# A change to a kernel

A Trainium2 kernel in raw Bass. Each change is traced through the code before it is run; then its result is given, and at the end why.

## The inputs

From the reference program:

~~~python
kernel_name = 'mk_pixart_resid_d2_seqx_r8_bb6ec2'
~~~

The reference program's inputs, by name, type and shape:

~~~text
x: float32 [32, 64, 128]
cond_1024: float32 [32, 128]
ctx_1024: float32 [32, 64, 128]
L0_xcond_W_attn: float32 [64, 256]
L0_xcond_b_attn: float32 [64]
L0_xcond_W_comb: float32 [128, 256]
L0_xcond_b_comb: float32 [128]
L0_xcond_W_ih: float32 [128, 128]
L0_xcond_b_ih: float32 [128]
L0_xcond_W_hh: float32 [128, 128]
L0_xcond_b_hh: float32 [128]
L0_xcond_W_out: float32 [128, 128]
L0_xcond_b_out: float32 [128]
L0_ffn_router_w: float32 [64, 128]
L0_ffn_e_bias: float32 [64]
L0_ffn_Wg: float32 [64, 128, 64]
L0_ffn_Wu: float32 [64, 128, 64]
L0_ffn_Wd: float32 [64, 64, 128]
L0_ffn_SWg: float32 [128, 128]
L0_ffn_SWu: float32 [128, 128]
L0_ffn_SWd: float32 [128, 128]
L1_xcond_attn1_wq: float32 [128, 1024]
L1_xcond_attn1_wk: float32 [128, 1024]
L1_xcond_attn1_wv: float32 [128, 1024]
L1_xcond_attn1_wo: float32 [1024, 128]
L1_xcond_attn1_bo: float32 [128]
L1_xcond_attn2_wq: float32 [128, 1024]
L1_xcond_attn2_wk: float32 [128, 1024]
L1_xcond_attn2_wv: float32 [128, 1024]
L1_xcond_attn2_wo: float32 [1024, 128]
L1_xcond_attn2_bo: float32 [128]
L1_xcond_ff_w1: float32 [128, 1024]
L1_xcond_ff_b1: float32 [1024]
L1_xcond_ff_w2: float32 [512, 128]
L1_xcond_ff_b2: float32 [128]
L1_xcond_norm1_w: float32 [128, 256]
L1_xcond_norm1_b: float32 [256]
L1_xcond_norm2_w: float32 [128, 256]
L1_xcond_norm2_b: float32 [256]
L1_xcond_norm3_w: float32 [128, 256]
L1_xcond_norm3_b: float32 [256]
L1_ffn_weight: float32 [128, 128]
L1_ffn_disha: float32 [64, 128]
~~~

## The kernel

This version passes the check below. Parts that the changes do not touch are left out, as marked.

~~~python
from contextlib import ExitStack
import concourse.bass as bass
from concourse import mybir
F32 = mybir.dt.float32
F16 = mybir.dt.float16
ALU = mybir.AluOpType
ACT = mybir.ActivationFunctionType
AX_X = mybir.AxisListType.X
P = 128
EPS = 1e-5
HALVES = ((0, 0), (0, 1), (1, 0))
SPLIT = 4097.0
WSCALE = 16.0
TAKEN = -3.0e38
IDLE_GAPS = 4
EXACT_OPS = 17
class Tally:
    def __init__(self, engine, sem, per):
        self.engine, self.sem, self.per = engine, sem, per
        self.base, self.n = 0, 0
    def resume(self, k):
        self.base = k * self.per
    def round(self, k):
        assert self.n in (0, self.per), (self.n, self.per)
        self.base, self.n = k * self.per, 0
    def end(self):
        assert self.n == self.per, (self.n, self.per)
    def mark(self, ins):
        ins.then_inc(self.sem, 1)
        self.n += 1
    def settle(self, ins):
        self.mark(ins)
        self.engine.wait_ge(self.sem, self.base + self.n)
def build(nc, ins, out):
    B, T, D = ins["x"].shape
    L = ins["ctx_1024"].shape[1]
    E, _, I = ins["L0_ffn_Wg"].shape
    TL = P // B
    NT = T // TL
    CH = 4
    TPC = NT // CH
    SPC = T // CH
    CT = SPC * B
    PAIRS = E // 2
    NPAIR = B // 2
    G = 8
    GE = E // G
    TOPG = 4
    DH = 64
    H = ins["L1_xcond_attn1_wq"].shape[1] // DH
    HP = H // 2
    FC = ins["L1_xcond_ff_w2"].shape[0] // P
    assert D == P and L == 64 and I == 64 and CT == 512 and H == 16 and TPC == 4
    ctx = ExitStack()
    with ctx:
        def sb(name, shape, dt=F32):
            return ctx.enter_context(nc.sbuf_tensor(name, shape, dt))
        def sem(name):
            return ctx.enter_context(nc.semaphore(name))
# ... lines 60 to 93 left out
        M = [sb(f"M{a}", [P, 2, H, P], F16) for a in range(2)]
        wv = sb("wv", [P, 2, 2, H * DH], F16)
        wo = [sb(f"wo{a}", [P, HP, P]) for a in range(2)]
        bo_row = [sb(f"bo_row{a}", [1, P]) for a in range(2)]
# ... lines 98 to 135 left out
        def xn2_half(m, x):
            return xn2_halves[:, bass.ds(m * 2 * CT + x * CT, CT)]
        stats = sb("stats", [P, TPC, 6])
        mv = sb("mv", [P, TPC, 2])
# ... lines 140 to 163 left out
        def feed(x, big, x3, xn, xnT, few, banks):
            t = {"th": big[:, 0:FC * CT].rearrange("p (c n) -> p c n", n=CT),
                 "hid": big[:, FC * CT:].rearrange("p (c n) -> p c n", n=CT), "x3": x3, "xn": xn, "xnT": xnT}
            t["stats"], t["mv"], t["rstd"] = (few[:, a:b] for a, b in ((0, 6 * TPC), (6 * TPC, 8 * TPC), (8 * TPC, 9 * TPC)))
            t["stats"] = t["stats"].rearrange("p (t n) -> p t n", n=6)
            t["mv"] = t["mv"].rearrange("p (t n) -> p t n", n=2)
            t["down_bank"], t["norm_bank"], t["last_bank"] = banks
            return t
        def tiles(v):
            return v.rearrange("p (t d) -> p t d", d=P)
        few = sfc[:, :, :].rearrange("p n e -> p (n e)")
        G_copy = ex[:, 2, :]
        feeds = {"A": feed("A", wd_f, x1c, xn2c[:, :, :], xn2T, few[:, 0:9 * TPC], (6, 0, 3)),
                 "B": feed("B", wu_f, tiles(wg_f[:, 0:CT]), tiles(wg_f[:, CT:2 * CT]), wg_f[:, 2 * CT:3 * CT],
                           few[:, 9 * TPC:18 * TPC], (7, 1, 4))}
        def up_banks(u):
            return u % 3, 3 + u % 3
        SLOTS = 4
        landing = thcb[:, :, :, :].rearrange("p a b n -> p (a b) n")
        halves_of = [[wg[:, 4 * c:4 * c + 4, x, :] for x in range(2)] for c in range(8)]
        halves_of.append([swgu[:, :, x, :] for x in range(2)])
        halves_of += [[wu[:, 4 * c:4 * c + 4, x, :] for x in range(2)] for c in range(8)]
        SHARED = 8
        WEIGHTS = len(halves_of)
        def landed(eng, c):
            eng.wait_ge(s[f"landed{c % SLOTS}"], 16 * (c // SLOTS + 1 + (c % SLOTS == SHARED % SLOTS and c >= SHARED)))
        def landing_view(c):
            return landing[:, c % SLOTS, 0:2 * P if c == SHARED else CT].rearrange("p (n d) -> p n d", d=P)
        def stream(x, gv, pp, po):
            g16 = gv[:, 0:2048].bitcast(F16).rearrange("p (x b h q) -> p x b h q", x=2, b=2, q=64)
            t = {"G": g16, "V": gv[:, 2048:4096].rearrange("p (b h d) -> p b h d", b=2, d=P),
                 "Pm": pp[:, 0:1024].rearrange("p (b h k) -> p b h k", b=2, k=64),
                 "Pn": pp[:, 1024:2048].rearrange("p (b h k) -> p b h k", b=2, k=64),
                 "PT": po[:, 0:1024].rearrange("p (b r d) -> p b r d", b=2, d=P),
                 "OT": po[:, 1024:2048].rearrange("p (h b q) -> p h b q", b=2, q=64)}
            few = thcb[:, 0 if x == "A" else 1, :, :].rearrange("p a b -> p (a b)")
            for n, name in enumerate(("x2s", "ctx32", "xin", "r1", "nrm", "h32", "h", "c")):
                t[name] = few[:, n * P:(n + 1) * P]
            for name in ("h", "c"):
                t[name] = t[name].bitcast(F16).rearrange("p (x d) -> p x d", x=2)
            for name, n in (("st", 6), ("mv", 2), ("rstd", 1)):
                t[name] = sb(f"{x}_{name}_sb", [P, n])
            for name in ("amax", "asum"):
                t[name] = sb(f"{x}_{name}_sb", [P, 2, HP])
            t["norm_bank"], t["W_bank"] = (6, 0) if x == "A" else (2, 1)
            t["G_banks"] = (2, 3, 6, 7) if x == "A" else (2, 3, 4, 5)
            t["pool_G"] = 2 if x == "A" else None
            t["dve_G"] = 3 if x == "A" else 4
            t["pool_P"] = (0, 1) if x == "A" else (0,)
            return t
        enc_f = encC[:, :, :, :].rearrange("p x j d -> p (x j d)").bitcast(F32)
        streams = {"A": stream("A", wg_f, wd_f[:, 0:2048], wd_f[:, 2048:4096]),
                   "B": stream("B", wu_f, xnT, enc_f)}
        ps = ctx.enter_context(nc.psum_tensor("ps", [P, 8, 512], F32))
        s = {n: sem(n) for n in (
            "ident_ready", "consts_ready", "waited_apart", "pick_ready", "x_in", "rnn_w_in", "ctx_in", "moe_w_in", "weights_hi", "weights_lo",
            *(f"landed{i}" for i in range(4)), "att_w_in", "qk_in", "norm_in", "out_stored",
            "setup_ps", "setup_dve", "setup_act", "split_hi", "dve_setup", "den0_ready", "xn_ready", "pool_chain", "exact_ready",
            "xnc_ready", "logits_ready", "nmax_ready", "exp_ready", "diag_ready", "eT_ready", "eb_hi", "eb_lo",
            "comb_ps_ready", "comb_ready", "hn_ready", "h_ready", "rnn_dve",
            "wout_ps", "flags_ready", "cnt_ready", "stats_ready", "rstd_ready", "norm_ready", "tr_ready",
            "x1T_ready", "xn2_next_ready", "xn2T_ready", "router_ps", "ez_ready", "coef_ready", "coefT_ps", "coefT_ready",
            "pro_dve", "gu_ps", "cb_ps", "th_ready", "cb_ready", "gu_ready", "hid_ready", "y_ready", "x2_ready",
            "unit_dve",
            "vbd_zero", "wv_in", "wv_split",
            *(f"{x}_{y}" for x in "AB" for y in (
                "slices", "ctx_split", "x2_ps", "stats", "rstd", "norm", "nT_ps", "h32", "h_hi", "h_lo", "G_ps", "G_hi", "G_lo",
                "V_ps", "V_sb", "S_ps", "sub", "exp", "rsum", "P_pool", "PT_ps", "PT_sb", "O_ps", "O_dve", "O_act",
                "W_ps", "done", "dve", "pool")),
            "A_G_copy", "A_G_pool", "B_P_dve",
            "f_up", "f_gelu", "f_hid", "f_dve", "f_pool", "f_out",
            *(f"f_{x}_{y}" for x in "AB" for y in ("stats", "rstd", "norm", "nT", "hT", "down", "nT2", "n2", "last")))}
        def apart(eng):
            eng.sem_inc(s["waited_apart"], 1)
        def bank(i):
            return ps[:, i, :]
        def step_banks(k):
            return (7, 6, 5, 4) if first(k) else (6, 6, 6, 6)
        def first(k):
            return isinstance(k, int) and k == 0
        COMB, ET, HN = (slice(2 * L + i * B, 2 * L + (i + 1) * B) for i in range(3))
        groups = []
        def tr(in_):
            return ("t", in_)
        groups.append(("rnn_w_in", [(0, tr(raw_attn[:, 0:D])), (L, tr(raw_attn[:, 0:D])),
                                    (2 * L, tr(raw_attn[:, D:])), (3 * L, tr(raw_attn[:, D:]))],
                       w_attnT[:, :, :].rearrange("p a b -> p (a b)"), None))
        groups.append(("rnn_w_in", [(0, tr(raw_comb[:, 0:D])), (P, tr(raw_comb[:, D:])), (2 * P, tr(raw_ih[:, :])),
                                    (3 * P, tr(raw_hh[:, :]))], w_T[:, :, :].rearrange("p a b -> p (a b)"), None))
        groups.append(("rnn_w_in", [(0, tr(raw_out[:, :])), (P, tr(raw_ffn[:, :])), (2 * P, tr(raw_cond[:, :])),
                                    (2 * P + B, tr(raw_router[:, :]))], w_T2[:, :], None))
        for g in range(4):
            groups.append(("ctx_in", [(i * P, tr(ctx_tok[:, 4 * g + i, :])) for i in range(4)],
                           ctxT[:, g * 512:(g + 1) * 512], None))
        for g in range(4):
            groups.append(("none", [(i * P, ("m", ctxT[:, (4 * g + i) * P:(4 * g + i + 1) * P], w_T[:, 1, :]))
                                    for i in range(4)],
                           tuple(encC[:, x, 4 * g:4 * g + 4, :] for x in range(2)), 3 + g))
        for g in range(4):
            groups.append(("xn_ready", [(i * P, tr(xn[:, 4 * g + i, :])) for i in range(4)],
                           xnT[:, g * 512:(g + 1) * 512], None))
        N_RNN = len(groups)
        for w in range(4):
# ... lines 267 to 270 left out
        for a in range(2):
            for g in range(4):
                heads = range(8 * (g // 2) + g % 2, 8 * (g // 2) + 8, 2)
                groups.append(("none", [((h % 8 // 2) * P, ("m", big[64 * (h % 2):64 * (h % 2) + 64, 2 * a, h // 2, :],
                                                       big[64 * (h % 2):64 * (h % 2) + 64, 2 * a + 1, h // 2, :]))
                                        for h in heads],
                               tuple(M[a][:, x, heads[0]:heads[0] + 7:2, :] for x in range(2)), N_RNN + 8 - 1))
        n_norm = len(groups)
        groups.append(("norm_in", [(j * B, ("m", norm_w[:, j // 2, (j % 2) * P:(j % 2 + 1) * P], condT))
                                   for j in range(6)], ss[:, :, :].rearrange("p a b -> p (a b)"), 2))
        N_SETUP = len(groups)
        def splits(g):
            return isinstance(groups[g][2], tuple)
        setup_sem = ["setup_dve" if splits(g) or g >= N_RNN and g % 2 else "setup_act" for g in range(N_SETUP)]
        setup_count = [setup_sem[:g + 1].count(setup_sem[g]) for g in range(N_SETUP)]
        split_count = [sum(splits(i) for i in range(g + 1)) for g in range(N_SETUP)]
        def evacuated(eng, g):
            eng.wait_ge(s[setup_sem[g]], setup_count[g])
        def all_evacuated(eng, g):
            for name in ("setup_dve", "setup_act"):
                if name in setup_sem[:g + 1]:
                    eng.wait_ge(s[name], setup_sem[:g + 1].count(name))
        def setup_bank(g):
            return bank(g % 8 if g < N_RNN else (g - N_RNN) % 4)
        LATE = {2 * i: N_RNN + i for i in range(N_SETUP - N_RNN)}
        LATE_OUT = {gap + (gap % 4 == 0): g for gap, g in LATE.items()}
        SPLITS = {**{4 * c + 3: c for c in range(SHARED + 1)}, **{56 + i: SHARED + 1 + i for i in range(8)}}
        def width(items):
            last, what = items[-1]
            n = what[1].shape[0] if what[0] == "t" else what[2].shape[-1]
            return last + n
        def evac_split(dve, g):
            hi, lo = groups[g][2]
            src = setup_bank(g).rearrange("p (a b) -> p a b", b=P)
            dve.wait_ge(s["setup_ps"], g + 1)
            nc.vector.tensor_copy(hi, src).then_inc(s["split_hi"], 1)
            dve.wait_ge(s["split_hi"], split_count[g])
            nc.vector.tensor_tensor(lo, src, hi, ALU.subtract).then_inc(s[setup_sem[g]], 1)
        def evac(eng, copy, g):
            dst = groups[g][2]
            eng.wait_ge(s["setup_ps"], g + 1)
            copy(dst, setup_bank(g)[:, 0:width(groups[g][1])]).then_inc(s[setup_sem[g]], 1)
        GAPS = IDLE_GAPS * SPC
        STOPS = {40: 0, 44: 1, 48: 2, 52: 3, 56: "sum", 57: "count", 58: "keep", 60: "scales"}
        PRO = {0: "project", 1: "residual", 2: "stats", 5: "norm", 6: "x1T", 7: "xn2T", 9: "router",
               **{gap: ("route", i) for i, gap in enumerate(g for g in range(10, 26) if g % IDLE_GAPS)}, 26: "coefT"}
        UNITS = PAIRS + 1
        U0 = 28
        unit_gap = [U0 + 2 * min(n, PAIRS - 1) for n in range(UNITS)]
        END_GAP = unit_gap[-1] + 6
        def units_at(gap, m, tail, delay=0):
            return [(chunk, n) for chunk, g in ((tail, gap + GAPS), (m, gap)) if chunk is not None
                    for n in range(UNITS) if unit_gap[n] + delay == g]
        def others(m, n):
            if isinstance(m, int) and m == 0 and n < 2:
                return None
            return m * UNITS + n - (1 if n else 0)
        def stages(eng, stage):
            stage(0, None, None, True)
            stage(1, 0, None, True)
            with eng.Fori(0, CH - 2) as j:
                stage(j + 2, j + 1, j, True)
            stage(CH, CH - 1, CH - 2, False)
            stage(CH + 1, None, CH - 1, False)
        def gaps_of(m, tail):
            return range(GAPS if m is not None or tail is None else END_GAP - GAPS + 1)
        ROUNDS = NPAIR // 2
        def turns(eng, score, output):
            def cycle(cur, prev):
                score("B", prev, norm=("A", cur), ended=("A", prev))
                score("A", cur, soft=("B", prev))
                output("B", prev, soft=("A", cur))
                output("A", cur, norm=("B", cur), ended=("B", prev))
            def body(i, before):
                cycle((i, 0), before)
                cycle((i, 1), (i, 0))
            body(0, None)
            with eng.Fori(0, ROUNDS - 1) as j:
                body(j + 1, (j, 1))
            cycle(None, (ROUNDS - 1, 1))
        def number(c):
            return 2 * c[0] + c[1]
        block = ctx.enter_context(nc.Block())
        @block.sync
        def _(sp):
            xv = ins["x"].rearrange("b (n t) d -> t b n d", t=TL)
            for tl in range(TL):
                sp.dma_start(xtok[tl * B:(tl + 1) * B, :, :], xv[tl]).then_inc(s["x_in"], 16)
            for a in range(2):
                sp.dma_start(ctx_tok[a * L:(a + 1) * L, :, :],
                             ins["ctx_1024"].rearrange("(j a) l d -> a l j d", a=2)[a]).then_inc(s["ctx_in"], 16)
            for a in range(2):
                for j, w in enumerate(("wq", "wk")):
                    sp.dma_start(raw_qk[:, 2 * a + j, :], ins[f"L1_xcond_attn{a + 1}_{w}"]).then_inc(s["qk_in"], 16)
            for a in range(2):
                sp.dma_start(wv32[:, a, :], ins[f"L1_xcond_attn{a + 1}_wv"]).then_inc(s["wv_in"], 16)
            sp.dma_start(swd[:, :], ins["L0_ffn_SWd"]).then_inc(s["moe_w_in"], 16)
            evacuated(sp, 6)
            for c in range(WEIGHTS):
                if c >= SLOTS:
                    sp.wait_ge(s["weights_lo"], c - SLOTS + 1)
                if c == SHARED + 1:
                    all_evacuated(sp, N_SETUP - 1)
                place, arrived = landing_view(c), s[f"landed{c % SLOTS}"]
                if c == SHARED:
                    for n, name in enumerate(("L0_ffn_SWg", "L0_ffn_SWu")):
                        sp.dma_start(place[:, n, :], ins[name]).then_inc(arrived, 16)
                else:
                    w, c0 = ("L0_ffn_Wg", c) if c < SHARED else ("L0_ffn_Wu", c - SHARED - 1)
                    sp.dma_start(landing[:, c % SLOTS, :].rearrange("p (e i) -> p e i", i=I),
                                 ins[w].rearrange("e h i -> h e i")[:, 8 * c0:8 * c0 + 8, :]).then_inc(arrived, 16)
            for a in range(2):
                sp.dma_start(wd[a * I:(a + 1) * I, :, :],
                             ins["L0_ffn_Wd"].rearrange("(n a) i h -> a i n h", a=2)[a]).then_inc(s["moe_w_in"], 16)
            for a in range(2):
                for half in range(2):
                    view = ins[f"L1_xcond_attn{a + 1}_wo"].rearrange("(r A s d) n -> A s d r n", A=2, s=2, d=DH)
                    for t in range(2):
                        sp.dma_start(wo[a][half * DH:(half + 1) * DH, t::2, :], view[half, t])\
                          .then_inc(s["att_w_in"], 16)
                sp.dma_start(bo_row[a][:, :], ins[f"L1_xcond_attn{a + 1}_bo"].unsqueeze(0)).then_inc(s["att_w_in"], 16)
# ... lines 392 to 401 left out
        ATT_DMAS = 2 * (4 + 1) + 4
        RNN_DMAS = 15
        MOE_DMAS = 3
        NORM_DMAS = 6
        @block.gpsimd
        def _(pool):
            chain = [0]
            def settle(ins_):
                chain[0] += 1
                ins_.then_inc(s["pool_chain"], 1)
                pool.wait_ge(s["pool_chain"], chain[0])
# ... lines 413 to 443 left out
            def pool_chunk(k, c):
                c0 = c * TPC
                def tok(t):
                    return t[:, bass.ds(c0, TPC), :]
                def col(v):
                    return v[:, bass.ds(c0, TPC)].unsqueeze(2).broadcast_to([P, TPC, P])
                qh, ql, p, w, t, u, e = (ex[:, i, :].rearrange("p (n d) -> p n d", d=P) for i in range(7))
                q = tok(xn)
# ... lines 452 to 480 left out
            def unit(m, n):
                done = m * UNITS + n
                pool.wait_ge(s["gu_ready"], done + 1)
                if n < PAIRS:
                    pool.wait_ge(s["cb_ready"], m * PAIRS + n + 1)
                if others(m, n) is not None:
                    pool.wait_ge(s["y_ready"], others(m, n))
                other = cbs[:, n % 2, :] if n < PAIRS else k_shared.broadcast_to([P, CT])
                nc.gpsimd.tensor_tensor(hid[:, n % 2, :], gu[:, n % 2, :], other, ALU.mult)\
                  .then_inc(s["hid_ready"], 1)
            def stage(k, m, tail, recur):
                for gap in gaps_of(m, tail):
                    if m is not None and PRO.get(gap) == "stats":
                        t = Tally(pool, s["rstd_ready"], 2)
                        t.round(m)
                        pool.wait_ge(s["stats_ready"], m + 1)
                        t.settle(nc.gpsimd.tensor_tensor(rstd[:, :], mv[:, :, 1], k_eps.broadcast_to([P, TPC]), ALU.add))
                        t.mark(nc.gpsimd.tensor_tensor(rstd[:, :], rstd[:, :], k_rsqrt.broadcast_to([P, TPC]), ALU.pow))
                    for chunk, n in units_at(gap, m, tail, 1):
                        unit(chunk, n)
            stages(pool, stage)
            pool.wait_ge(s["gu_ps"], CH * UNITS)
            nc.gpsimd.memset(streams["A"]["V"], 0.0).then_inc(s["vbd_zero"], 1)
            pool.wait_ge(s["vbd_zero"], 2)
            def norm_part(x, c):
                if c is None:
                    return
                t, (i, a) = streams[x], c
                tally = tallies[x]
                if a == 0:
                    tally.round(i)
                for n in ((0, 1) if a == 0 else (2,)):
                    pool.wait_ge(s[f"{x}_stats"], 3 * i + n + 1)
                    tally.settle(nc.gpsimd.tensor_tensor(t["rstd"][:, :], t["mv"][:, 1:2], k_eps, ALU.add))
                    nc.gpsimd.tensor_tensor(t["rstd"][:, :], t["rstd"][:, :], k_rsqrt, ALU.pow)\
                      .then_inc(s[f"{x}_rstd"], 1)
                if a == 0:
                    pool.wait_ge(s[f"{x}_slices"], 2 * i + 2)
                    nc.gpsimd.tensor_tensor(t["c"][:, 1, :], t["ctx32"][:, :], t["c"][:, 0, :], ALU.subtract)\
                      .then_inc(s[f"{x}_ctx_split"], 1)
            def soft_part(x, c):
                if c is None:
                    return
                t, q = streams[x], number(c)
                for b in t["pool_P"]:
                    pool.wait_ge(s[f"{x}_rsum"], 2 * q + b + 1)
                    nc.gpsimd.tensor_tensor(t["Pn"][:, b], t["Pm"][:, b],
                                            t["asum"][:, b, :].unsqueeze(2).broadcast_to([P, HP, 64]), ALU.mult)\
                      .then_inc(s[f"{x}_P_pool"], 1)
            def g_low(x, c):
                if c is not None and streams[x]["pool_G"] is not None:
                    t, g = streams[x], streams[x]["pool_G"]
                    pool.wait_ge(s[f"{x}_G_copy"], number(c) + 1)
                    lo, hi = (t["G"][:, n, :, 4 * g:4 * g + 4, :].rearrange("p b h q -> p h b q") for n in (1, 0))
                    nc.gpsimd.tensor_tensor(lo, G_copy.rearrange("p (h b q) -> p h b q", h=4, b=2), hi, ALU.subtract)\
                      .then_inc(s[f"{x}_G_pool"], 1)
            def score(x, c, norm=None, soft=None, ended=None):
                g_low(x, c)
                output(x, c, norm, soft, ended)
            def output(x, c, norm=None, soft=None, ended=None):
                if norm:
                    norm_part(*norm)
                if soft:
                    soft_part(*soft)
# ... lines 545 to 557 left out
        def _(act):
# ... lines 559 to 573 left out
            for n in range(3):
                act.dma_start(norm_b[:, 2 * n:2 * n + 2],
                              ins[f"L1_xcond_norm{n + 1}_b"].rearrange("(c p) -> p c", p=P),
                              allow_slow_non_contiguous=True).then_inc(s["norm_in"], 16)
            copy = nc.scalar.copy
            def setup(g):
                evac(act, copy, g)
            for g in range(N_RNN):
                if setup_sem[g] == "setup_act":
                    setup(g)
            def rnn_exp(k, st):
                t = k * SPC + st
                act.wait_ge(s["nmax_ready"], t + 1)
                nc.scalar.activation(e_sb[:, :], bank(step_banks(k)[0])[0:B, 0:2 * L], ACT.Exp, bias=nmax[:, :],
                                     accum_out=esum[:, :]).then_inc(s["exp_ready"], 1)
            def rnn_tanh(k, st):
                t = k * SPC + st
                act.wait_ge(s["hn_ready"], t + 1)
                nc.scalar.activation(Hc[:, st, :], bank(step_banks(k)[3])[:, HN], ACT.Tanh, bias=bh[:, :])\
                  .then_inc(s["h_ready"], 1)
            def xn_chunk(k):
                if not first(k):
                    act.wait_ge(s["hn_ready"], k * SPC)
                nc.scalar.copy(xnc[:, :], xnT[:, bass.ds(k * CT, CT)]).then_inc(s["xnc_ready"], 1)
            def part(m, p):
                if p == "x1T":
                    act.wait_ge(s["tr_ready"], 2 * m + 1)
                    act.wait_ge(s["wv_split"], 1)
                    nc.scalar.copy(xT[:, :, bass.ds(m * SPC, SPC)].rearrange("p b t -> p t b"),
                                   bank(7).rearrange("p (t b) -> p t b", b=B)).then_inc(s["x1T_ready"], 1)
                elif p == "router":
                    act.wait_ge(s["router_ps"], m + 1)
                    nc.scalar.activation(ez[:, :, :], bank(7)[:, 0:TPC * E].rearrange("p (n e) -> p n e", e=E),
                                         ACT.Exp, scale=-1.0).then_inc(s["ez_ready"], 1)
            def unit(m, n):
                if n == 0:
                    act.wait_ge(s["coefT_ps"], m + 1)
                    if not first(m):
                        act.wait_ge(s["cb_ps"], m * PAIRS)
                    nc.scalar.copy(coefT[:, :], bank(7)[:, 0:256].bitcast(F16)).then_inc(s["coefT_ready"], 1)
                done = m * UNITS + n
                act.wait_ge(s["gu_ps"], done + 1)
# ... lines 616 to 646 left out
            evacuated(act, 2)
            nc.scalar.copy(Hc[:, SPC - 1, :], condT).then_inc(s["h_ready"], 1)
            all_evacuated(act, N_RNN - 1)
            stages(act, stage)
            act.wait_ge(s["x2_ready"], CH)
            act.wait_ge(s["vbd_zero"], 2)
            xT_f = xT[:, :, :].rearrange("p b t -> p (b t)")
            def slices(x, c):
                if c is not None and c[1] == 0:
                    t, pair = streams[x], c[0] * 2 + (x == "B")
                    nc.scalar.copy(t["x2s"][:, :], xT_f[:, bass.ts(pair, P)]).then_inc(s[f"{x}_slices"], 1)
                    nc.scalar.copy(t["ctx32"][:, :], ctxT[:, bass.ts(pair, P)])
                    nc.scalar.copy(t["c"][:, 0, :], ctxT[:, bass.ts(pair, P)]).then_inc(s[f"{x}_slices"], 1)
            def exps(x, c, b):
                if c is not None:
                    t = streams[x]
                    act.wait_ge(s[f"{x}_sub"], 2 * number(c) + b + 1)
                    nc.scalar.activation(t["Pm"][:, b], t["Pm"][:, b], ACT.Exp, scale=1.0 / DH ** 0.5)\
                      .then_inc(s[f"{x}_exp"], 1)
            def score(x, c, norm=None, soft=None, ended=None):
                t = streams[x]
                if norm:
                    slices(*norm)
                for g in range(4):
                    if c is not None:
                        act.wait_ge(s[f"{x}_G_ps"], 4 * number(c) + g + 1)
                        nc.scalar.copy(t["G"][:, 0, :, 4 * g:4 * g + 4, :].rearrange("p b h q -> p h b q"),
                                       bank(t["G_banks"][g]).rearrange("p (h b q) -> p h b q", h=4, b=2)).then_inc(s[f"{x}_G_hi"], 1)
                        if g == t["pool_G"]:
                            nc.scalar.copy(G_copy, bank(t["G_banks"][g])).then_inc(s[f"{x}_G_copy"], 1)
                    if soft and g in (1, 3):
                        exps(*soft, g // 2)
                if c is not None:
                    act.wait_ge(s[f"{x}_V_ps"], number(c) + 1)
                    for b in range(2):
                        for A in range(2):
                            src = ps[64 * b:64 * b + 64, 2:4, :].rearrange("p k (r a x) -> p (k r) a x", a=2, x=2 * DH)
                            nc.scalar.copy(
                                t["V"][64 * A:64 * A + 64, b, :, 64 * A:64 * A + 64].rearrange("p (r t) x -> p r t x", t=2),
                                src[:, :, A, :].rearrange("p r (t x) -> p r t x", t=2)).then_inc(s[f"{x}_V_sb"], 1)
            def output(x, c, norm=None, soft=None, ended=None):
                t = streams[x]
                if norm:
                    slices(*norm)
                if c is not None:
                    for b in range(2):
                        act.wait_ge(s[f"{x}_PT_ps"], 2 * number(c) + b + 1)
                        nc.scalar.copy(t["PT"][:, b], bank(6 + b).rearrange("p (r x) -> p r x", x=P))\
                          .then_inc(s[f"{x}_PT_sb"], 1)
                if soft:
                    exps(*soft, 0)
                    exps(*soft, 1)
                if c is not None:
                    act.wait_ge(s[f"{x}_O_ps"], 2 * number(c) + 2)
                    nc.scalar.copy(t["OT"][:, HP // 2:, :, :].rearrange("p h b q -> p (h b q)"), bank(7)).then_inc(s[f"{x}_O_act"], 1)
            turns(act, score, output)
            with act.Fori(0, CH // 2) as j:
                for u in range(2 * FC):
                    x, c = "AB"[u // FC], u % FC
                    act.wait_ge(s["f_up"], (j * 2 * FC + u) * 2 + 2)
                    nc.scalar.activation(feeds[x]["th"][:, c, :], bank(up_banks(u)[1]), ACT.Gelu,
                                         bias=b1c[:, FC + c:FC + c + 1]).then_inc(s["f_gelu"], 1)
                for x in "AB":
                    act.wait_ge(s[f"f_{x}_nT2"], j + 1)
                    nc.scalar.copy(feeds[x]["xnT"], bank(feeds[x]["norm_bank"])).then_inc(s[f"f_{x}_n2"], 1)
        @block.vector
        def _(dve):
            V = nc.vector
            chain = [0]
            def settle(ins_):
                chain[0] += 1
                ins_.then_inc(s["dve_setup"], 1)
                dve.wait_ge(s["dve_setup"], chain[0])
# ... lines 720 to 747 left out
            def split(hi, lo, a, t, u):
                settle(V.tensor_scalar(t, a, SPLIT, None, mul))
                settle(V.tensor_tensor(u, t, a, sub))
                settle(V.tensor_tensor(hi, t, u, sub))
                settle(V.tensor_tensor(lo, a, hi, sub))
# ... lines 753 to 771 left out
            def setup(g):
                if splits(g):
                    evac_split(dve, g)
                else:
                    evac(dve, V.tensor_copy, g)
# ... lines 777 to 921 left out
            def unit(m, n):
                done = m * UNITS + n
                dve.wait_ge(s["th_ready"], done + 1)
                if others(m, n) is not None or n == 1:
                    dve.wait_ge(s["gu_ready"], done)
                V.scalar_tensor_tensor(ga[:, :], th[:, n % 2, :], 1.0, bank(n % 2), add, mul)\
                 .then_inc(s["unit_dve"], 1)
                dve.wait_ge(s["unit_dve"], done + 1)
                if others(m, n) is not None:
                    dve.wait_ge(s["hid_ready"], others(m, n))
                V.tensor_tensor(gu[:, n % 2, :], ga[:, :], bank(2 + n % 2), mul).then_inc(s["gu_ready"], 1)
            def add_units(m):
                dve.wait_ge(s["y_ready"], (m + 1) * UNITS)
                dst = xT[:, :, bass.ds(m * SPC, SPC)].rearrange("p b t -> p t b")
                dve.wait_ge(s["x1T_ready"], m + 1)
                V.tensor_tensor(dst, dst, bank(5).rearrange("p (t b) -> p t b", b=B), add)\
                 .then_inc(s["x2_ready"], 1)
            def stage(k, m, tail, recur):
# ... lines 940 to 943 left out
                for gap in gaps_of(m, tail):
# ... lines 945 to 958 left out
                    if tail is not None and gap + GAPS == END_GAP:
                        if m is None:
                            dve.wait_ge(s["gu_ps"], CH * UNITS)
                            V.memset(streams["B"]["V"], 0.0).then_inc(s["vbd_zero"], 1)
                        add_units(tail)
                    for chunk, n in units_at(gap, m, tail, 1):
# ... lines 965 to 968 left out
            def pair_stats(x, v):
                t = streams[x]
                tallies[x].settle(V.bn_stats(t["st"][:, :], v))
                apart(dve)
                V.bn_aggr(t["mv"][:, :], t["st"][:, :]).then_inc(s[f"{x}_stats"], 1)
            def normed(x, c, n, dst, v):
                t = streams[x]
                dve.wait_ge(s[f"{x}_rstd"], 3 * c[0] + n + 1)
                return V.tensor_scalar(dst, v, t["mv"][:, 0:1], t["rstd"][:, :], sub, mul)
            def finish(x, c):
                if c is None:
                    return
                t, (i, a) = streams[x], c
                dve.wait_ge(s[f"{x}_W_ps"], number(c) + 1)
                w = bank(t["W_bank"])[:, 0:P]
                if a == 0:
# ... lines 985 to 990 left out
            def norm_part(x, c, step):
                if c is None:
                    return
                t, (i, a) = streams[x], c
                q, pair = number(c), i * 2 + (x == "B")
                low = bank(t["norm_bank"])
                if step == 0:
                    if a == 0:
                        tallies[x].round(i)
                        dve.wait_ge(s[f"{x}_x2_ps"], i + 1)
                        tallies[x].settle(V.tensor_copy(x2tok[:, bass.ds(pair, 1), :].rearrange("p n d -> p (n d)"),
                                                        low[:, P:2 * P]))
                        pair_stats(x, low[:, P:2 * P])
                    else:
                        pair_stats(x, t["r1"][:, :])
                elif step == 1:
                    if a == 0:
                        tallies[x].settle(normed(x, c, 0, t["xin"][:, :], low[:, P:2 * P]))
                        pair_stats(x, t["xin"][:, :])
                elif step == 2:
                    normed(x, c, a + 1, t["nrm"][:, :], (t["r1"] if a else t["xin"])[:, :]).then_inc(s[f"{x}_norm"], 1)
                else:
                    dve.wait_ge(s[f"{x}_nT_ps"], q + 1)
                    for b in range(2):
                        V.tensor_scalar(t["h32"][:, b * 64:(b + 1) * 64], low[:, b * 64:(b + 1) * 64],
                                        ss[:, 2 * a, bass.ds(pair * 2 + b, 1)], ss[:, 2 * a + 1, bass.ds(pair * 2 + b, 1)],
                                        mul, add).then_inc(s[f"{x}_h32"], 1)
                    dve.wait_ge(s[f"{x}_h32"], 2 * q + 2)
                    V.tensor_copy(t["h"][:, 0, :], t["h32"][:, :]).then_inc(s[f"{x}_h_hi"], 1)
                    dve.wait_ge(s[f"{x}_h_hi"], q + 1)
                    V.tensor_tensor(t["h"][:, 1, :], t["h32"][:, :], t["h"][:, 0, :], sub).then_inc(s[f"{x}_h_lo"], 1)
            def soft_max(x, c, b):
                if c is not None:
                    t = streams[x]
                    tallies[x].resume(c[0])
                    dve.wait_ge(s[f"{x}_S_ps"], 2 * number(c) + b + 1)
                    S = bank(4 + b).rearrange("p (h k) -> p h k", k=64)
                    tallies[x].settle(V.tensor_reduce(t["amax"][:, b, :], S, AX_X, ALU.max))
                    V.tensor_tensor(t["Pm"][:, b], S, t["amax"][:, b, :].unsqueeze(2).broadcast_to([P, HP, 64]), sub)\
                     .then_inc(s[f"{x}_sub"], 1)
            def soft_sum(x, c, b):
                if c is not None:
                    t = streams[x]
                    dve.wait_ge(s[f"{x}_exp"], 2 * number(c) + b + 1)
                    tallies[x].settle(V.tensor_reduce(t["asum"][:, b, :], t["Pm"][:, b], AX_X, add))
                    V.reciprocal(t["asum"][:, b, :], t["asum"][:, b, :]).then_inc(s[f"{x}_rsum"], 1)
                    if b not in t["pool_P"]:
                        dve.wait_ge(s[f"{x}_rsum"], 2 * number(c) + b + 1)
                        V.tensor_tensor(t["Pn"][:, b], t["Pm"][:, b],
                                        t["asum"][:, b, :].unsqueeze(2).broadcast_to([P, HP, 64]), mul)\
                         .then_inc(s[f"{x}_P_dve"], 1)
            def g_low(x, c, g):
                if c is not None and g != streams[x]["pool_G"]:
                    t = streams[x]
                    dve.wait_ge(s[f"{x}_G_hi"], 4 * number(c) + g + 1)
                    lo, hi = (t["G"][:, n, :, 4 * g:4 * g + 4, :].rearrange("p b h q -> p h b q") for n in (1, 0))
                    V.tensor_tensor(lo, bank(t["G_banks"][g]).rearrange("p (h b q) -> p h b q", h=4, b=2), hi, sub)\
                     .then_inc(s[f"{x}_G_lo"], 1)
            def score(x, c, norm=None, soft=None, ended=None):
                if soft:
                    soft_max(*soft, 0)
                    g_low(x, c, 0)
                    g_low(x, c, 1)
                    soft_max(*soft, 1)
                    g_low(x, c, 2)
                    g_low(x, c, 3)
                    soft_sum(*soft, 0)
                    soft_sum(*soft, 1)
                else:
                    finish(*ended)
                    norm_part(*norm, 0)
                    g_low(x, c, 0)
                    g_low(x, c, 1)
                    norm_part(*norm, 1)
                    g_low(x, c, 2)
                    g_low(x, c, 3)
                    norm_part(*norm, 2)
                    norm_part(*norm, 3)
            def output(x, c, norm=None, soft=None, ended=None):
                if soft:
                    soft_max(*soft, 0)
                    soft_max(*soft, 1)
                else:
                    finish(*ended)
                    norm_part(*norm, 0)
                    norm_part(*norm, 1)
                if c is not None:
                    t = streams[x]
                    dve.wait_ge(s[f"{x}_O_ps"], 2 * number(c) + 1)
                    V.tensor_copy(t["OT"][:, 0:HP // 2, :, :].rearrange("p h b q -> p (h b q)"), bank(6)).then_inc(s[f"{x}_O_dve"], 1)
                if soft:
                    soft_sum(*soft, 0)
                    soft_sum(*soft, 1)
                else:
                    norm_part(*norm, 2)
                    norm_part(*norm, 3)
            turns(dve, score, output)
            for x in "AB":
                dve.wait_ge(s[f"{x}_done"], ROUNDS)
            ft = Tally(dve, s["f_dve"], 2 * (2 * (TPC + TPC - 1) + 3))
            with dve.Fori(0, CH // 2) as j:
                ft.round(j)
                def feed_stats(x, v):
                    t = feeds[x]
                    for i in range(TPC):
                        ft.mark(V.bn_stats(t["stats"][:, i, :], v(i)))
                    dve.wait_ge(s["f_dve"], ft.base + ft.n)
                    apart(dve)
                    for i in range(TPC):
                        last = V.bn_aggr(t["mv"][:, i, :], t["stats"][:, i, :])
                        if i < TPC - 1:
                            ft.mark(last)
                    last.then_inc(s[f"f_{x}_stats"], 1)
                def feed_norm(x, n, v):
                    t = feeds[x]
                    dve.wait_ge(s[f"f_{x}_rstd"], j * 2 + n + 1)
                    for i in range(TPC):
                        V.tensor_scalar(t["xn"][:, i, :], v(i), t["mv"][:, i, 0:1], t["rstd"][:, i:i + 1], sub, mul)\
                         .then_inc(s[f"f_{x}_norm"], 1)
                def chunk(x):
                    return j * 2 + "AB".index(x)
                def a2(x):
                    return lambda i: a2tok[:, bass.ds(chunk(x) * TPC + i, 1), :].rearrange("p n d -> p (n d)")
                for x in "AB":
                    feed_stats(x, a2(x))
# ... lines 1116 to 1146 left out
        def _(pe):
# ... lines 1148 to 1180 left out
                def logits_of_x(st):
                    mm(logits, xnc[:, st * B:(st + 1) * B], w_attnT[:, 0, :], start=True, stop=False)
                    mm(logits, ones_row[0:1, 0:B], battn_row[:, :], start=False, stop=False)
# ... lines 1184 to 1265 left out
                    mm(bank(4), pick[:, n, :], coefT[:, :],
                       start=True, stop=True).then_inc(s["cb_ps"], 1)
            def down(m, n):
                if n == 0 and not first(m):
                    pe.wait_ge(s["x2_ready"], m)
                pe.wait_ge(s["hid_ready"], m * UNITS + n + 1)
                mm(bank(5), wd[:, n, :] if n < PAIRS else swd[:, :], hid[:, n % 2, :],
                   start=(n == 0), stop=(n == UNITS - 1)).then_inc(s["y_ready"], 1)
            def stage(k, m, tail, recur):
                for gap in gaps_of(m, tail):
                    st, place = divmod(gap, IDLE_GAPS)
                    if recur:
                        rnn(k, st, place)
                    if first(k) and gap in LATE:
                        setup(LATE[gap])
                    if first(k) and STOPS.get(gap) == "count":
                        pe.wait_ge(s["flags_ready"], 1)
                        mm(bank(3)[:, 0:NT], upto[:, :], flags[:, :], start=True, stop=False)
                        mm(bank(3)[:, 0:NT], same[:, :], excl[:, :], start=False, stop=True).then_inc(s["cnt_ready"], 1)
                    if m is not None and gap in PRO:
                        part(m, PRO[gap])
                    for chunk, n in units_at(gap, m, tail, 5):
                        down(chunk, n)
                    for chunk, n in units_at(gap, m, tail):
                        unit(chunk, n)
            stages(pe, stage)
            pe.wait_ge(s["att_w_in"], 16 * ATT_DMAS)
            pe.wait_ge(s["wv_split"], 1)
            def x2_transpose(x, c):
                if c is not None and c[1] == 0:
                    t = streams[x]
                    pe.wait_ge(s[f"{x}_slices"], 2 * c[0] + 1)
                    if x == "B":
                        pe.wait_ge(s["A_V_sb"], 4 * number(c) + 4)
                    nc.tensor.transpose(bank(t["norm_bank"])[:, P:2 * P], t["x2s"][:, :], ident[:, :])\
                      .then_inc(s[f"{x}_x2_ps"], 1)
            def norm_transpose(x, c):
                if c is not None:
                    t = streams[x]
                    pe.wait_ge(s[f"{x}_norm"], number(c) + 1)
                    nc.tensor.transpose(bank(t["norm_bank"])[:, 0:P], t["nrm"][:, :], ident[:, :])\
                      .then_inc(s[f"{x}_nT_ps"], 1)
            def score(x, c, norm=None, soft=None, ended=None):
                if norm:
                    x2_transpose(*norm)
                if c is not None:
                    t, q, a = streams[x], number(c), c[1]
                    src = t["h"] if a == 0 else t["c"]
                    o, before = ("A", (c[0], a)) if x == "B" else ("B", soft[1])
                    if before is not None:
                        pe.wait_ge(s[f"{o}_V_sb"], 4 * number(before) + 4)
                    pe.wait_ge(s[f"{x}_h_lo"], q + 1)
                    for g in range(4):
                        if g >= 2 and before is not None and x == "B":
                            pe.wait_ge(s[f"{o}_sub"], 2 * number(before) + g - 1)
                        for h in range(4):
                            for n, (u, v) in enumerate(HALVES):
                                m = mm(bank(t["G_banks"][g])[:, h * P:(h + 1) * P], M[a][:, u, 4 * g + h, :], t["h"][:, v, :],
                                       start=(n == 0), stop=(n == 2))
                        m.then_inc(s[f"{x}_G_ps"], 1)
                    if a == 1:
                        pe.wait_ge(s[f"{x}_ctx_split"], c[0] + 1)
                    pe.wait_ge(s[f"{x}_G_lo"], t["dve_G"] * q + 2)
                    for v in range(2):
                        for n, (u, w) in enumerate(HALVES):
                            m = mm(bank(2 + v), src[:, u, :], wv[:, a, w, v * 512:(v + 1) * 512],
                                   start=(n == 0), stop=(n == 2))
                    m.then_inc(s[f"{x}_V_ps"], 1)
                if norm:
                    norm_transpose(*norm)
                if c is not None:
                    pe.wait_ge(s[f"{x}_G_lo"], t["dve_G"] * (q + 1))
                    if t["pool_G"] is not None:
                        pe.wait_ge(s[f"{x}_G_pool"], q + 1)
                    for b in range(2):
                        if x == "A" and before is not None:
                            pe.wait_ge(s["B_sub"], 2 * number(before) + b + 1)
                        for h in range(HP):
                            for n, (u, v) in enumerate(HALVES):
                                m = mm(bank(4 + b)[:, h * 64:(h + 1) * 64],
                                       t["G"][:, u, b, 2 * h:2 * h + 2, :].rearrange("p h q -> p (h q)"),
                                       src[:, v, b * 64:(b + 1) * 64], start=(n == 0), stop=(n == 2))
                        m.then_inc(s[f"{x}_S_ps"], 1)
            def output(x, c, norm=None, soft=None, ended=None):
                if norm:
                    x2_transpose(*norm)
                if c is not None:
                    t, q, a = streams[x], number(c), c[1]
                    for b in range(2):
                        if b in t["pool_P"]:
                            pe.wait_ge(s[f"{x}_P_pool"], len(t["pool_P"]) * q + b + 1)
                        else:
                            pe.wait_ge(s[f"{x}_P_dve"], q + 1)
                        for k in range(HP // 2):
                            m = nc.tensor.transpose(bank(6 + b)[:, k * P:(k + 1) * P],
                                                    t["Pn"][:, b, 2 * k:2 * k + 2, :].rearrange("p h k -> p (h k)"),
                                                    ident[:, :])
                        m.then_inc(s[f"{x}_PT_ps"], 1)
                    w = bank(t["W_bank"])[:, 0:P]
                    mm(w, ones_row[:, :], bo_row[a][:, :], start=True, stop=False)
                    pe.wait_ge(s[f"{x}_V_sb"], 4 * q + 4)
                    for part in range(2):
                        for b in range(2):
                            if part == 0:
                                pe.wait_ge(s[f"{x}_PT_sb"], 2 * q + b + 1)
                            for i in range(HP // 2):
                                h = part * HP // 2 + i
                                m = mm(bank(6 + part)[:, i * P + b * 64:i * P + b * 64 + 64], t["V"][:, b, h, :],
                                       t["PT"][:, b, h // 2, (h % 2) * 64:(h % 2 + 1) * 64], start=True, stop=True)
                        m.then_inc(s[f"{x}_O_ps"], 1)
                if norm:
                    norm_transpose(*norm)
                if c is not None:
                    for h in range(HP):
                        if h == 0:
                            pe.wait_ge(s[f"{x}_O_dve"], q + 1)
                        elif h == HP // 2:
                            pe.wait_ge(s[f"{x}_O_act"], q + 1)
                        m = mm(w, t["OT"][:, h, :, :].rearrange("p b q -> p (b q)"), wo[a][:, h, :],
                               start=False, stop=(h == HP - 1))
                    m.then_inc(s[f"{x}_W_ps"], 1)
            turns(pe, score, output)
            with pe.Fori(0, CH // 2) as j:
                for x in "AB":
                    t = feeds[x]
                    pe.wait_ge(s[f"f_{x}_norm"], j * 2 * TPC + TPC)
                    for i in range(TPC):
                        last = nc.tensor.transpose(bank(t["down_bank"])[:, i * P:(i + 1) * P], t["xn"][:, i, :], ident[:, :])
                    last.then_inc(s[f"f_{x}_nT"], 1)
                for u in range(2 * FC):
                    x, c = "AB"[u // FC], u % FC
                    if c == 0:
                        pe.wait_ge(s[f"f_{x}_hT"], j + 1)
                    if u >= 3:
# ... lines 1400 to 1423 left out
_OUT = (32, 64, 128)
def kernel(**inputs):
# ... lines 1426 to 1430 left out
    for name, value in inputs.items():
        a = np.ascontiguousarray(value)
        arrays[f"in_{name}"] = a
        aps[name] = nc.dram_tensor(f"in_{name}", a.shape, mybir.dt.from_np(a.dtype), kind="ExternalInput").ap()
    out = nc.dram_tensor("out_x", _OUT, F32, kind="ExternalOutput").ap()
    build(nc, aps, out)
    r = run_bass_kernel_spmd(nc, [arrays], core_ids=[0])
    return r.results[0]["out_x"]
~~~

## The check

Each version is built for the chip and then run in the instruction-level simulator with its race detector on. The run must end, and the outputs must be finite and agree with the reference within bounds. A version can fail by a data race, a semaphore race, a deadlock, NaN or inf, wrong values, a read of memory that it has not written, or a refusal by the build. The simulator fills memory that was never written with NaN and refuses most reads of bytes that still belong to an earlier tile.

## Change 1, to the kernel above

~~~diff
--- before.py
+++ after.py
@@ -209,6 +209,7 @@
             t["G_banks"] = (2, 3, 6, 7) if x == "A" else (2, 3, 4, 5)
             t["pool_G"] = 2 if x == "A" else None
             t["dve_G"] = 3 if x == "A" else 4
+            t["act_V"] = [(1, 0), (0, 0), (0, 1), (1, 1)][:4 if x == "A" else 3]
             t["pool_P"] = (0, 1) if x == "A" else (0,)
             return t
         enc_f = encC[:, :, :, :].rearrange("p x j d -> p (x j d)").bitcast(F32)
@@ -230,7 +231,7 @@
                 "slices", "ctx_split", "x2_ps", "stats", "rstd", "norm", "nT_ps", "h32", "h_hi", "h_lo", "G_ps", "G_hi", "G_lo",
                 "V_ps", "V_sb", "S_ps", "sub", "exp", "rsum", "P_pool", "PT_ps", "PT_sb", "O_ps", "O_dve", "O_act",
                 "W_ps", "done", "dve", "pool")),
-            "A_G_copy", "A_G_pool", "B_P_dve",
+            "A_G_copy", "A_G_pool", "B_P_dve", "B_V_dve",
             "f_up", "f_gelu", "f_hid", "f_dve", "f_pool", "f_out",
             *(f"f_{x}_{y}" for x in "AB" for y in ("stats", "rstd", "norm", "nT", "hT", "down", "nT2", "n2", "last")))}
         def apart(eng):
@@ -348,6 +349,14 @@
             with eng.Fori(0, ROUNDS - 1) as j:
                 body(j + 1, (j, 1))
             cycle(None, (ROUNDS - 1, 1))
+        def v_blocks(x, b, A):
+            src = ps[64 * b:64 * b + 64, 2:4, :].rearrange("p k (r a x) -> p (k r) a x", a=2, x=2 * DH)
+            return (streams[x]["V"][64 * A:64 * A + 64, b, :, 64 * A:64 * A + 64].rearrange("p (r t) x -> p r t x", t=2),
+                    src[:, :, A, :].rearrange("p r (t x) -> p r t x", t=2))
+        def v_copied(eng, x, n):
+            eng.wait_ge(s[f"{x}_V_sb"], len(streams[x]["act_V"]) * n)
+            if x == "B":
+                eng.wait_ge(s["B_V_dve"], n)
         def number(c):
             return 2 * c[0] + c[1]
         block = ctx.enter_context(nc.Block())
@@ -678,12 +687,8 @@
                         exps(*soft, g // 2)
                 if c is not None:
                     act.wait_ge(s[f"{x}_V_ps"], number(c) + 1)
-                    for b in range(2):
-                        for A in range(2):
-                            src = ps[64 * b:64 * b + 64, 2:4, :].rearrange("p k (r a x) -> p (k r) a x", a=2, x=2 * DH)
-                            nc.scalar.copy(
-                                t["V"][64 * A:64 * A + 64, b, :, 64 * A:64 * A + 64].rearrange("p (r t) x -> p r t x", t=2),
-                                src[:, :, A, :].rearrange("p r (t x) -> p r t x", t=2)).then_inc(s[f"{x}_V_sb"], 1)
+                    for quarter in t["act_V"]:
+                        nc.scalar.copy(*v_blocks(x, *quarter)).then_inc(s[f"{x}_V_sb"], 1)
             def output(x, c, norm=None, soft=None, ended=None):
                 t = streams[x]
                 if norm:
@@ -1047,6 +1052,7 @@
                     V.tensor_tensor(lo, bank(t["G_banks"][g]).rearrange("p (h b q) -> p h b q", h=4, b=2), hi, sub)\
                      .then_inc(s[f"{x}_G_lo"], 1)
             def score(x, c, norm=None, soft=None, ended=None):
+                t = streams[x]
                 if soft:
                     soft_max(*soft, 0)
                     g_low(x, c, 0)
@@ -1065,6 +1071,9 @@
                     g_low(x, c, 2)
                     g_low(x, c, 3)
                     norm_part(*norm, 2)
+                    if c is not None:
+                        dve.wait_ge(s["B_V_sb"], len(t["act_V"]) * number(c) + 1)
+                        V.tensor_copy(*v_blocks("B", 1, 1)).then_inc(s["B_V_dve"], 1)
                     norm_part(*norm, 3)
             def output(x, c, norm=None, soft=None, ended=None):
                 if soft:
@@ -1296,7 +1305,7 @@
                     t = streams[x]
                     pe.wait_ge(s[f"{x}_slices"], 2 * c[0] + 1)
                     if x == "B":
-                        pe.wait_ge(s["A_V_sb"], 4 * number(c) + 4)
+                        v_copied(pe, "A", number(c) + 1)
                     nc.tensor.transpose(bank(t["norm_bank"])[:, P:2 * P], t["x2s"][:, :], ident[:, :])\
                       .then_inc(s[f"{x}_x2_ps"], 1)
             def norm_transpose(x, c):
@@ -1313,7 +1322,7 @@
                     src = t["h"] if a == 0 else t["c"]
                     o, before = ("A", (c[0], a)) if x == "B" else ("B", soft[1])
                     if before is not None:
-                        pe.wait_ge(s[f"{o}_V_sb"], 4 * number(before) + 4)
+                        v_copied(pe, o, number(before) + 1)
                     pe.wait_ge(s[f"{x}_h_lo"], q + 1)
                     for g in range(4):
                         if g >= 2 and before is not None and x == "B":
@@ -1363,7 +1372,7 @@
                         m.then_inc(s[f"{x}_PT_ps"], 1)
                     w = bank(t["W_bank"])[:, 0:P]
                     mm(w, ones_row[:, :], bo_row[a][:, :], start=True, stop=False)
-                    pe.wait_ge(s[f"{x}_V_sb"], 4 * q + 4)
+                    v_copied(pe, x, q + 1)
                     for part in range(2):
                         for b in range(2):
                             if part == 0:
~~~

### Trace

1. The hunks in order.
 - `stream` gains `t["act_V"]`: A has four pairs (1,0),(0,0),(0,1),(1,1). B has the first three.
 - The semaphore table gains `B_V_dve`.
 - New helper `v_blocks(x, b, A)` gives a V destination and its source in PSUM banks 2 and 3. `v_copied(eng, x, n)` waits on `{x}_V_sb` and, for B, on `B_V_dve`.
 - ScalarE `score`: the nested b/A loop becomes a loop over `act_V`.
 - VectorE `score`: `t = streams[x]`, and in the else branch a wait on `B_V_sb` with a copy of B's quarter (1,1), between `norm_part` steps 2 and 3.
 - TensorE: three waits of `4 * ... + 4` become `v_copied`, in `x2_transpose`, `score` and `output`.

2. Counts. For A, `len(act_V)` is 4, so `v_copied(pe, "A", number(c) + 1)` waits for 4q+4, as before. For B, ScalarE now adds 3 per turn, and the wait is 3(q+1) together with `B_V_dve` >= q+1. At q=0 these are 3 and 1. At q=3 they are 12 and 4. At the last turn, q = 2*ROUNDS-1, they are 6*ROUNDS and 2*ROUNDS. VectorE adds one per non-None B turn, so the numbers are met exactly.

3. Does the else branch run only for B? `cycle` calls `score("B", prev, norm=..., ended=...)` without soft, and `score("A", cur, soft=("B", prev))` with a tuple, which is truthy even when prev is None. So the else branch has x="B", which fits the hard-coded names. The first cycle has c None and skips the copy. The last cycle has prev=(ROUNDS-1,1) and makes it, although `norm_part` returns early there.

4. Geometry. `v_blocks` keeps the old expressions. For (1,1) the source is PSUM partitions 64..127, banks 2 and 3, viewed as r=4, t=2, x=64. The destination is `V[64:128, 1, :, 64:128]`, eight heads split into 4 by 2 by 64. Shapes agree. VectorE may read PSUM and write SBUF, and both operands are fp32. The four pairs are still all covered for B: three on ScalarE, one on VectorE. Their SBUF destinations differ in partition half or in b, so no bytes overlap.

5. Is the new read ordered after the V matmuls? VectorE waits `B_V_sb` >= 3q+1. Only ScalarE increments that semaphore, with its copies. The increment numbered 3q+1 belongs to quarter (1,0) of turn q, issued after `act.wait_ge(s[f"{x}_V_ps"], number(c) + 1)`. The matmul completion therefore precedes the VectorE copy. One engine raises the semaphore in its FIFO order, so no other increment can stand in for it.

6. Can the two readers collide in PSUM? The Trainium skill's PSUM page says two engines may not touch the same bank and 32-partition quadrant at once, reads included, while different quadrants of one bank are allowed. ScalarE's order for B is (1,0), then (0,0), (0,1). The first reads partitions 64..127 and has completed when the VectorE wait passes. The other two read partitions 0..63, quadrants 0 and 1. VectorE reads quadrants 2 and 3. With the old order starting at b=0 this would have been different; here the reordered list separates them.

7. Could TensorE overwrite banks 2 and 3 while VectorE still reads? After B's V matmuls, TensorE writes bank 6 (`norm_transpose` for A) and banks 4 and 5 (S). Next is `score("A", cur)`: its `x2_transpose` is absent, since norm is None, and its G matmuls into banks 2, 3 follow `v_copied(pe, "B", number(before) + 1)` with before = prev, which includes `B_V_dve`. In the last cycle score A has c None, and `output("B", prev)` waits `v_copied(pe, x, q + 1)` before the V products and all later work. B's own x2 transpose into bank 2 comes in `output("A", cur)`, later still. ScalarE's next reads of banks 2, 3 are behind A's `G_ps`, itself behind that wait.

8. Could VectorE write V while TensorE still reads the previous turn's V? VectorE's own output wait is only `O_ps` >= 2q+1, which covers half the products. However, `output("A", cur, ..., ended=("B", prev))` runs `finish`, whose printed line waits `B_W_ps` >= number(c)+1. That increment follows all O products in TensorE program order, and matmuls complete in that order. ScalarE's `O_ps` wait for 2q+2 also precedes the `B_V_sb` increment used. The first write comes after VectorE's own memset of B's V: ScalarE waits `vbd_zero` >= 2 before any copy, and VectorE waits for ScalarE's copy. That chain closes it.

9. Do the readers of V see the new quarter? O products read `t["V"][:, b, h, :]` after `v_copied(pe, x, q + 1)`, which for B requires both semaphores. For A all four quarters stay on ScalarE.

10. Does the new wait block something? VectorE waits for ScalarE's first V copy, which needs `B_V_ps`. TensorE reaches the V matmuls after `B_G_lo` >= 4q+2, and VectorE has issued all four `g_low` calls before the wait. ScalarE's four `G_hi` copies need only `G_ps`. `B_ctx_split` comes from GpSimd's norm part for B, an earlier call. TensorE's later `norm_transpose` for A needs `A_norm`, which step 2 raises before the new wait. The moved-back step 3 waits for `A_nT_ps`, which follows V in TensorE order anyway. TensorE's G groups 2 and 3 need `A_sub` of the same turn, raised by VectorE in the preceding cycle. No cycle forms.

11. VectorE neighbours. Step 2 writes `nrm`; the copy reads PSUM and writes V; step 3 reads bank 6 and writes `h32`. No data passes between the copy and either neighbour. The A and B tallies are untouched, since `B_V_dve` is separate. The name table totals about 155 semaphores.

12. Parts of `finish` and of the GpSimd tail are left out. No judgement is placed on them.

13. Forecast: the version should pass. The riskiest new access is VectorE's read of banks 2 and 3 beside ScalarE's. It is closed by `dve.wait_ge(s["B_V_sb"], len(t["act_V"]) * number(c) + 1)` with (1,0) first in `act_V`. The release of those banks is closed by `v_copied` with `B_V_dve`.

Verdict before the run: it passes the check (chance of passing: 91 in 100).

### Result

The version passed the check.

## Why change 1 passed

A near version failed with a data race:

~~~text
PsumBankConflict: PSUM bank conflict (core 0): Activation READ(ps) and the earlier DVE READ(ps) both use PSUM bank 2, partitions 64-95, and nothing orders them: the earlier instruction is DVE instruction #1224 and engine Activation is only synchronized with DVE instructions through #1220.
Prior Instruction I-4745 : DVE TensorCopy wait:S[B_V_ps]>=1 out=[dt.float32@wu_set+265280:[[4096, 64], [128, 8], [1, 64]]] in=[dt.float32@ps_set+263296:[[4096, 64], [256, 4], [1, 128]]]  update:S[B_V_dve]++1
Current Instruction I-2254 : ACT TensorCopy out=[dt.float32@wu_set+3072:[[4096, 64], [128, 8], [1, 64]]] in=[dt.float32@ps_set+263168:[[4096, 64], [256, 4], [1, 128]]]  update:S[B_V_sb]++1
~~~

From that version to this one:

~~~diff
--- before.py
+++ after.py
@@ -210,5 +210,5 @@
             t["pool_G"] = 2 if x == "A" else None
             t["dve_G"] = 3 if x == "A" else 4
-            t["act_V"] = [(b, A) for b in range(2) for A in range(2)][:4 if x == "A" else 3]
+            t["act_V"] = [(1, 0), (0, 0), (0, 1), (1, 1)][:4 if x == "A" else 3]
             t["pool_P"] = (0, 1) if x == "A" else (0,)
             return t
@@ -1053,4 +1053,5 @@
                      .then_inc(s[f"{x}_G_lo"], 1)
             def score(x, c, norm=None, soft=None, ended=None):
+                t = streams[x]
                 if soft:
                     soft_max(*soft, 0)
@@ -1072,5 +1073,5 @@
                     norm_part(*norm, 2)
                     if c is not None:
-                        dve.wait_ge(s["B_V_ps"], number(c) + 1)
+                        dve.wait_ge(s["B_V_sb"], len(t["act_V"]) * number(c) + 1)
                         V.tensor_copy(*v_blocks("B", 1, 1)).then_inc(s["B_V_dve"], 1)
                     norm_part(*norm, 3)
~~~

The easiest place to break is the shared read of PSUM banks 2 and 3. B's quarters with b=1, `(1, 0)` on ScalarE and `(1, 1)` on VectorE, both read partitions 64 to 127, quadrants 2 and 3. The PSUM page of the Trainium skill counts two engines in one bank and quadrant as a collision, reads included, while different quadrants are free.

In the near version `act_V` gave ScalarE (0,0), (0,1), (1,0), and VectorE waited only for `B_V_ps`. Both engines could then read the same quadrants. The message shows this pair: I-4745, `update:S[B_V_dve]++1`, against I-2254, `update:S[B_V_sb]++1`, in bank 2, partitions 64-95.

This version puts `(1, 0)` first and waits `dve.wait_ge(s["B_V_sb"], len(t["act_V"]) * number(c) + 1)`. At turn q that is 3q+1, which only the completed (1,0) copy supplies. ScalarE's two remaining copies read partitions 0 to 63. Both edits are needed: with the old order, 3q+1 would mean quarter (0,0), and (1,0) would stay unordered (not run).

Reuse of banks 2 and 3 and the reads of V are held by `v_copied`, which for B asks for `B_V_sb` at 3(q+1) and `B_V_dve` at q+1. The old readers of V are released through `B_W_ps` in `finish`.

On a chip. No chip run of this version is shown, and a pass in the simulator leaves that open.

The trace in hindsight. The forecast was right. Step 6 decided it, resting on step 5's count: the order `(1, 0)`, (0,0), (0,1) with the 3q+1 wait keeps the engines in different quadrants. Its remark that the order starting at b=0 "would have been different" agrees with the near version's message, though that version also waited on `B_V_ps`. The recounts hold: 3 and 1 at q=0, 12 and 4 at q=3, 6*ROUNDS and 2*ROUNDS at the end; 154 semaphores against "about 155". The pass bears out step 10's finding of no deadlock and steps 7 and 8 on reuse, in the simulator only. Step 8 uses a printed line of the partly left out `finish`; step 12 passes no judgement on the unseen parts.

To carry over. When part of a PSUM evacuation moves to a second engine, compare the partition quadrants of every copy on both engines, and check that the count waited for names the copy that shares the moved one's bank and quadrant, since reads against reads also collide.
